# A change to a kernel

A Trainium2 kernel in raw Bass. Each change is traced through the code before it is run; then its result is given, and at the end why.

## The inputs

From the reference program:

~~~python
kernel_name = 'mk_xattn_ffn_d1_seqx_r4_41db5a'
~~~

The reference program's inputs, by name, type and shape:

~~~text
x: float32 [8, 256, 256]
ctx_1024: float32 [8, 120, 256]
mask_SxS2_bk1: bool [256, 120]
mask_BxS2_bf0: bool [8, 120]
L0_xattn_Wq: float32 [256, 256]
L0_xattn_bq: float32 [256]
L0_xattn_Wk: float32 [256, 256]
L0_xattn_bk: float32 [256]
L0_xattn_Wv: float32 [256, 256]
L0_xattn_bv: float32 [256]
L0_xattn_Wo: float32 [256, 256]
L0_xattn_bo: float32 [256]
L0_ffn_router_w: float32 [256, 8]
L0_ffn_router_b: float32 [8]
L0_ffn_expert_w: float32 [8, 256, 256]
L0_ffn_expert_b: float32 [8, 256]
~~~

## The kernel

This version passes the check below. Parts that the changes do not touch are left out, as marked.

~~~python
from contextlib import ExitStack
import concourse.bass as bass
from concourse import mybir
F32 = mybir.dt.float32
F32R = mybir.dt.float32r
BF16 = mybir.dt.bfloat16
U8 = mybir.dt.uint8
U32 = mybir.dt.uint32
ALU = mybir.AluOpType
ACT = mybir.ActivationFunctionType
AX_X = mybir.AxisListType.X
P = 128
BIG = float(2 ** 100)
EPS = 1e-5
def xattn_moe_kernel(nc, x, ctx_in, attn_mask, key_mask, Wq, bq, Wk, bk, Wv, bv, Wo, bo,
                     router_w, router_b, expert_w, expert_b, out):
    B, T, D = x.shape
    S = ctx_in.shape[1]
    E = router_w.shape[1]
    H = 16
    DK = D // H
    SCALE = 1.0 / float(DK) ** 0.5
    KC = D // P
    TH = T // P
    HC = H // KC
    G = 4
    NF = H // 2
    NM = TH * H // G
    NT = B * TH
    SB = B - 2
    NS = SB * TH
    NB = NS + E - 1
    EP = E // 2
    NU = TH * EP
    HR = 4
    es = ExitStack()
    scr_h = nc.dram_tensor("sorted_h", [NB * P, D], F32).ap()
    scr_y = nc.dram_tensor("sorted_y", [NB * P, D], F32).ap()
    with es:
        def sb(name, shape, dt=F32):
            return es.enter_context(nc.sbuf_tensor(name, shape, dt))
        def sem(name):
            return es.enter_context(nc.semaphore(name))
# ... lines 44 to 66 left out
        XR = B
# ... lines 68 to 92 left out
        PR = 4
# ... lines 94 to 112 left out
        j128 = sb("j128", [P, NS])
        jblk = sb("jblk", [P, NB])
        zer = sb("zer", [P, D])
        oh = sb("oh", [P, NT, E], BF16)
# ... lines 117 to 128 left out
        slot = sb("slot", [P, NS], U32)
        cmpb = sb("cmpb", [P, NB, E])
        bef = sb("bef", [P, NB])
        be = sb("be", [P, NB], mybir.dt.int32)
        hb, yb = e_nat[:, 0:HR, :], e_nat[:, HR:2 * HR, :]
        bH = sb("bH", [P, 2, KC, P], F32R)
# ... lines 135 to 146 left out
        ps = [es.enter_context(nc.psum_tensor(f"ps{i}", [P, 512], F32)) for i in range(8)]
        TR, PJ, OV = ps[0], ps[1], ps[7]
        MX = [ps[2], ps[3]]
        ST = [ps[4], ps[5]]
        RT = ps[6]
        RTk = RT[:, :].rearrange("p (k t) -> p k t", k=KC)
        TRk = TR[:, :].rearrange("p (k t) -> p k t", k=KC)
        PJk = PJ[:, :].rearrange("p (k t) -> p k t", k=KC)
        OVg = OV[:, :].rearrange("p (g t) -> p g t", g=2)
        WB = [MX[0], MX[1], ST[0], ST[1]]
        S_ = {}
        def s(name):
            if name not in S_:
                S_[name] = sem(name)
            return S_[name]
        for n in ("d_w d_e d_bias d_z d_c0 d_c1 d_k0 d_k1 d_out d_sc "
                  "c_pool c_dve p_w p_dn v_dn a_T a_dT a_w v_w a_e v_e "
                  "g_r1 g_r2 p_xT p_q p_cT p_k p_v p_st p_pv p_mx p_T p_ot p_on p_op p_hT p_lg p_lt p_dT p_bs p_y "
                  "a_xH a_qH a_cH a_kH a_kb a_exp a_onH a_hH a_lg a_le "
                  "v_ve1 v_xn v_xL v_qL v_cL v_kL v_kbL v_va v_tb v_mx v_ov v_on v_rd v_onL v_x1 v_ve2 v_hn v_hL v_lc v_lg v_dsp v_acc v_y "
                  "a_ov g_xbo v_cum v_rk a_r v_r p_rk v_be v_idx p_bT a_bH v_bL p_by a_y v_fin "
                  "dve").split() + [f"d_x{b}" for b in range(B)] + [f"d_hb{i}" for i in range(HR)] + [f"d_gy{i}" for i in range(NS)] + [f"d_ys{i}" for i in range(HR)]:
            s(n)
        block = es.enter_context(nc.Block())
        ITER = range(-2, B + 2)
        MAXIMA = [[0, 1], [2], [3], [4], [5], [6], [7], []]
        def hidden_buf(b):
            return (xH, xL) if b == B - 1 else (hH, hL)
        def unit(u):
            b, n = SB + u // NU, u % NU
            return b, n // TH, n % TH, (ST[0], ST[1], MX[0], MX[1])[u % 4]
        TURN = [MX[0][:, 0:D], ST[0][:, 0:D]]
        PROD = [MX[1][:, 0:D], ST[1][:, 0:D]]
        @block.sync
        def _(sp):
            def load(b):
                sp.dma_start(xr[:, b, :, :], x[b].rearrange("(h p) d -> p h d", p=P)).then_inc(s(f"d_x{b}"), 16)
                if b >= 2:
                    sp.wait_ge(s("p_cT"), b - 1)
                sp.dma_start(ctxs[:, b % 2, :], ctx_in[b]).then_inc(s(f"d_c{b % 2}"), 16)
                if b >= 2:
                    sp.wait_ge(s("v_tb"), b - 1)
                sp.dma_start(kp8[:, b % 2, :], key_mask[b].partition_broadcast(P)).then_inc(s(f"d_k{b % 2}"), 16)
            load(0)
            for i, w in enumerate((Wq, Wk, Wv, Wo)):
                sp.dma_start(w_nat[:, i, :, :], w.rearrange("(k p) d -> p k d", p=P)).then_inc(s("d_w"), 16)
            sp.dma_start(bq_c[:, :], bq.rearrange("(m p) -> p m", p=P), allow_slow_non_contiguous=True).then_inc(s("d_bias"), 16)
            sp.dma_start(bk_c[:, :], bk.rearrange("(m p) -> p m", p=P), allow_slow_non_contiguous=True).then_inc(s("d_bias"), 16)
            sp.dma_start(am8[:, :, :], attn_mask.rearrange("(h p) s -> p h s", p=P)).then_inc(s("d_bias"), 16)
            sp.dma_start(bo_b[:, :], bo.partition_broadcast(P)).then_inc(s("d_bias"), 16)
            sp.dma_start(bv_b[:, :], bv.partition_broadcast(P)).then_inc(s("d_bias"), 16)
            sp.dma_start(rb_b[:, :], router_b.partition_broadcast(P)).then_inc(s("d_bias"), 16)
            sp.dma_start(eb[:, :], expert_b).then_inc(s("d_bias"), 16)
            sp.dma_start(r_nat[:, :, :], router_w.rearrange("(k p) e -> p k e", p=P)).then_inc(s("d_bias"), 16)
            load(1)
            sp.dma_start(e_nat[:, :, :], expert_w.rearrange("e (k p) d -> k p e d", p=P)[0]).then_inc(s("d_e"), 16)
            sp.wait_ge(s("c_dve"), 3)
            sp.dma_start(scr_h.rearrange("(p n) d -> p n d", p=P),
                         zer[:, :].unsqueeze(1).to_broadcast([P, NB, D])).then_inc(s("d_z"), 16)
            load(2)
            load(3)
            sp.wait_ge(s("v_e"), 1)
            sp.dma_start(e_nat[:, :, :], expert_w.rearrange("e (k p) d -> k p e d", p=P)[1]).then_inc(s("d_e"), 16)
            for b in range(4, B):
                load(b)
            def load_block(j):
                if j >= HR:
                    sp.wait_ge(s("p_bT"), j - HR + 1)
                sp.dma_start(hb[:, j % HR, :], scr_h[j * P:(j + 1) * P, :]).then_inc(s(f"d_hb{j % HR}"), 16)
            def store_block(j):
                sp.wait_ge(s("a_y"), j + 1)
                sp.dma_start(scr_y[j * P:(j + 1) * P, :], yb[:, j % HR, :]).then_inc(s(f"d_ys{j % HR}"), 16)
            sp.wait_ge(s("v_e"), KC)
            sp.wait_ge(s("d_sc"), 16 * NS)
            for j in range(HR):
                load_block(j)
            for j in range(NB):
                if j + HR < NB:
                    load_block(j + HR)
                store_block(j)
            for t in list(range(NS, NT)) + list(range(NS)):
                if t < NS:
                    sp.wait_ge(s("v_fin"), t + 1)
                else:
                    sp.wait_ge(s("v_dn"), (t // TH - SB) * NU + (EP - 1) * TH + t % TH + 1)
                sp.dma_start(out[t // TH, (t % TH) * P:(t % TH + 1) * P, :], xr[:, t // TH, t % TH, :]).then_inc(s("d_out"), 16)
            sp.wait_ge(s("d_out"), 16 * NT)
        @block.gpsimd
        def _(pool):
# ... lines 236 to 246 left out
            pool.iota(j128[:, :], pattern=[[P, NS]], base=0, channel_multiplier=0,
                      allow_small_or_imprecise_dtypes=True).then_inc(c, 1)
            pool.iota(jblk[:, :], pattern=[[1, NB]], base=0, channel_multiplier=0,
                      allow_small_or_imprecise_dtypes=True).then_inc(c, 1)
            pool.wait_ge(c, 11)
# ... lines 252 to 267 left out
            def rsqrt1(b):
                pool.wait_ge(s("v_ve1"), b + 1)
                if b >= 1:
                    pool.wait_ge(s("v_xn"), b)
                pool.tensor_tensor(rs1[:, :], ve1[:, :], mhalf[:, :], ALU.pow).then_inc(s("g_r1"), 1)
            def add_bo(b):
                pool.wait_ge(s("v_xn"), b + 1)
                pool.tensor_tensor(xr[:, b, :, :], xr[:, b, :, :], bo_b[:, :].unsqueeze(1).to_broadcast([P, TH, D]),
                                   ALU.add).then_inc(s("g_xbo"), 1)
            def rsqrt2(b):
                pool.wait_ge(s("v_ve2"), b + 1)
                if b >= 1:
                    pool.wait_ge(s("v_hn"), b)
                pool.tensor_tensor(rs2[:, :], ve2[:, :], mhalf[:, :], ALU.pow).then_inc(s("g_r2"), 1)
            def scatter():
                pool.wait_ge(s("v_idx"), 1)
                pool.wait_ge(s("d_z"), 16)
                for t in range(NS):
                    pool.indirect_dma_start(scr_h, bass.IndirectOffsetOnAxis(ap=slot[:, t:t + 1], axis=0),
                                            hn[:, t, :], None).then_inc(s("d_sc"), 16)
            def gather():
                for i in range(HR):
                    pool.wait_ge(s(f"d_ys{i}"), 16 * len([j for j in range(NB) if j % HR == i]))
                for t in range(NS):
                    pool.indirect_dma_start(gy[:, t, :], None, scr_y,
                                            bass.IndirectOffsetOnAxis(ap=slot[:, t:t + 1], axis=0)).then_inc(s(f"d_gy{t}"), 16)
            rsqrt1(0)
            pool.wait_ge(s("d_bias"), 16 * 8)
            add_bo(0)
            for i in ITER:
                if 0 < i + 2 < B:
                    rsqrt1(i + 2)
                    add_bo(i + 2)
                if 0 <= i - 1 < B:
                    rsqrt2(i - 1)
                if i - 2 == SB - 1:
                    scatter()
            gather()
        def dense(i, f):
            if i == B:
                n = [0, 1, 2, 3, 4, 5, 6, 7, NU]
                return range(n[f], n[f + 1])
            return range(0)
        def dense_sum(i, f):
            if i == B:
                n = [0, 0, 0, 0, 0, 2, 4, 6, NU][f:f + 2]
                return range(n[0], n[1])
            return range(0)
        def steps(i, f):
            if i == B + 1:
                return range(2 * f, 2 * f + 2)
            return range(0)
        STEPS_LEFT = range(2 * NF, NB + 1)
        DENSE_LEFT = range(NU, 2 * NU)
        RTb = RT[:, 0:KC * T // 2].bitcast(BF16).rearrange("p (c t) -> p c t", c=KC)
        @block.tensor
        def _(pe):
            pe.wait_ge(s("c_pool"), 19)
            for i in range(4):
                pe.wait_ge(s("d_w"), 64)
                for kin in range(KC):
                    for ko in range(KC):
                        t = pe.transpose(WB[i][:, kin * D + ko * P:kin * D + (ko + 1) * P],
                                         w_nat[:, i, ko, kin * P:(kin + 1) * P], identf[:, :])
                t.then_inc(s("p_w"), 1)
            def three(out_ap, l, r):
                n = 0
                for k in range(KC):
                    for a, c in ((l[0], r[0]), (l[0], r[1]), (l[1], r[0])):
                        n += 1
                        t = pe.matmul(out_ap, a(k), c(k), start=(n == 1), stop=(n == 3 * KC))
                return t
            def turn4(src):
                for k in range(KC):
                    for h in range(TH):
                        t = pe.transpose(TRk[:, k, h * P:(h + 1) * P], src(h, k), identf[:, :])
                return t
            def a_ctx_turn(b):
                pe.wait_ge(s(f"d_c{b % 2}"), 16 * (b // 2 + 1))
                for k in range(KC):
                    t = pe.transpose(TR[:, k * S:(k + 1) * S], ctxs[:, b % 2, k * P:(k + 1) * P], identf[0:S, 0:S])
                t.then_inc(s("p_cT"), 1)
            def a_keys(b):
                pe.wait_ge(s("v_cL"), b + 1)
                for m in range(KC):
                    t = three(PJ[:, m * S:(m + 1) * S],
                              (lambda k: wH[:, 1, k, m * P:(m + 1) * P], lambda k: wL[:, 1, k, m * P:(m + 1) * P]),
                              (lambda k: cH[:, k, :], lambda k: cL[:, k, :]))
                t.then_inc(s("p_k"), 1)
            def a_values(b):
                t = three(TR[0:S, 0:D], (lambda k: cH[:, k, :], lambda k: cL[:, k, :]),
                          (lambda k: wH[:, 2, k, :], lambda k: wL[:, 2, k, :]))
                t.then_inc(s("p_v"), 1)
            def a_x_turn(b):
                pe.wait_ge(s("v_xn"), b + 1)
                turn4(lambda h, k: xn[:, h, k * P:(k + 1) * P]).then_inc(s("p_xT"), 1)
            def a_queries(b):
                pe.wait_ge(s("v_xL"), b + 1)
                for m in range(KC):
                    t = three(PJk[:, m, :],
                              (lambda k: wH[:, 0, k, m * P:(m + 1) * P], lambda k: wL[:, 0, k, m * P:(m + 1) * P]),
                              (lambda k: xH[:, k, :], lambda k: xL[:, k, :]))
                t.then_inc(s("p_q"), 1)
            def mx(b, i):
# ... lines 372 to 377 left out
                if n >= 2:
                    pe.wait_ge(s("v_mx"), n - 1)
                o = MX[i % 2][:, 0:G * S]
                hd = c * HC + q * G
                pe.matmul(o, qH[:, b % 3, c, h * P:(h + 1) * P], kbH[:, b % 3, hd:hd + G, :], start=True, stop=False)
                pe.matmul(o, identb[:, :], tb[:, b % 2, h, c, 0:S].unsqueeze(1).to_broadcast([P, G, S]),
                          start=False, stop=True).then_inc(s("p_mx"), 1)
            def turn_bias(b):
                pe.wait_ge(s("v_mx"), NM * (b + 1))
                for c in range(KC):
                    for h in range(TH):
                        t = pe.transpose(RTb[:, c, h * P:(h + 1) * P], tb[:, b % 2, h, c, :], identb[:, :])
                t.then_inc(s("p_T"), 1)
            def st(b, f):
                n = NF * b + f
                if f == 0:
                    pe.wait_ge(s("a_T"), b + 1)
# ... lines 395 to 398 left out
                for j in range(2):
                    hd = 2 * f + j
                    c = hd // HC
                    o = ST[f % 2][0:S, j * T:(j + 1) * T]
                    pe.matmul(o, kbH[:, b % 3, hd, :], qH[:, b % 3, c, :], start=True, stop=False)
                    pe.matmul(o, kbL[:, b % 2, hd, :], qH[:, b % 3, c, :], start=False, stop=False)
# ... lines 405 to 407 left out
            def pv(b, g):
                pe.wait_ge(s("a_exp"), NF * b + 2 * g + 2)
                pe.wait_ge(s("v_va"), b + 1)
                if g % 2 == 0 and (b or g):
                    pe.wait_ge(s("a_ov"), 2 * b + g // 2)
                for j in range(G):
                    hd = G * g + j
                    t = pe.matmul(OVg[32 * j:32 * j + 32, g % 2, :], va[:, b % 3, hd, :, :],
                                  pr[:, (hd // 2) % PR, hd % 2, :], start=True, stop=True)
                t.then_inc(s("p_pv"), 1)
            def c_out_turn(b):
                pe.wait_ge(s("a_ov"), 2 * b + 2)
                for h, bank in enumerate((TR, PJ)):
                    if h == 0:
                        read("v_va", b + 3)
                        read("v_hL", b - 1)
                    else:
                        read("v_kL", b + 3)
                    for g in range(H // G):
                        t = pe.transpose(bank[:, g * P:(g + 1) * P], ou[:, g, h * P:(h + 1) * P], identf[:, :])
                    t.then_inc(s("p_ot"), 1)
            def c_norm_turn(b):
                pe.wait_ge(s("v_on"), TH * (b + 1))
                turn4(lambda h, k: on[:, h, k * P:(k + 1) * P]).then_inc(s("p_on"), 1)
            def c_project(b):
                pe.wait_ge(s("v_onL"), b + 1)
                for h in range(TH):
                    t = three(PJk[:, h, :],
                              (lambda k: oH[:, k, h * P:(h + 1) * P], lambda k: oL[:, k, h * P:(h + 1) * P]),
                              (lambda k: wH[:, 3, k, :], lambda k: wL[:, 3, k, :]))
                t.then_inc(s("p_op"), 1)
            def c_hidden_turn(b):
                pe.wait_ge(s("v_hn"), b + 1)
                turn4(lambda h, k: hn[:, TH * b + h, k * P:(k + 1) * P]).then_inc(s("p_hT"), 1)
            def c_logits(b):
                pe.wait_ge(s("v_hL"), b + 1)
                hi, lo = hidden_buf(b)
                t = three(RT[0:E, 0:T], (lambda k: rH[:, k, :], lambda k: rL[:, k, :]),
                          (lambda k: hi[:, k, :], lambda k: lo[:, k, :]))
                t.then_inc(s("p_lg"), 1)
            def r_turn(b):
                pe.wait_ge(s("a_lg"), b + 1)
                for h in range(TH):
                    t = pe.transpose(RT[:, h * E:(h + 1) * E], lgT[:, h * P:(h + 1) * P], identf[0:E, 0:E])
                t.then_inc(s("p_lt"), 1)
            def r_gates_turn(b):
                pe.wait_ge(s("v_dsp"), b + 1)
                for h in range(TH):
                    t = pe.transpose(RT[0:E, h * P:(h + 1) * P], dsp[:, b % 2, h, :], identf[:, :])
                t.then_inc(s("p_dT"), 1)
            def r_bias(b):
                for h in range(TH):
                    t = pe.matmul(RTk[:, h, :], dT[:, h * P:(h + 1) * P], eb[:, :], start=True, stop=True)
                t.then_inc(s("p_bs"), 1)
            def r_ranks():
                n = NS * E
                pe.matmul(RT[:, 0:n], utri[:, :], oh[:, 0:NS, :], start=True, stop=False)
                pe.matmul(RT[:, 0:n], onesb[:, :], cum[:, 0:NS, :], start=False, stop=True)
                pe.matmul(RT[:, n:n + E], onesb[:, :], cum[:, NS, :], start=True, stop=True).then_inc(s("p_rk"), 1)
            experts = {}
            def block_step(j):
                if j < NB:
                    if j == 0:
                        pe.wait_ge(s("v_be"), 1)
                        pe.wait_ge(s("v_dn"), NU)
                    experts[j] = pe.value_load(be[0:1, j:j + 1], min_val=0, max_val=E - 1)
                    pe.wait_ge(s(f"d_hb{j % HR}"), 16 * (j // HR + 1))
                    if j >= 2:
                        pe.wait_ge(s("v_bL"), j - 1)
                    for k in range(KC):
                        t = pe.transpose(TURN[j % 2][:, k * P:(k + 1) * P], hb[:, j % HR, k * P:(k + 1) * P], identf[:, :])
                    t.then_inc(s("p_bT"), 1)
                if j >= 1:
                    m = j - 1
                    e = experts.pop(m)
                    pe.wait_ge(s("v_bL"), m + 1)
                    if m >= 2:
                        pe.wait_ge(s("a_y"), m - 1)
                    three(PROD[m % 2].rearrange("p (o d) -> p o d", o=1),
                          (lambda k: bH[:, m % 2, k, :], lambda k: bL[:, m % 2, k, :]),
                          (lambda k: eH[:, k, bass.ds(e, 1), :], lambda k: eL[:, k, bass.ds(e, 1), :])).then_inc(s("p_by"), 1)
            def dense_unit(u):
                b, p, h, bank = unit(u)
                if u == 0:
                    pe.wait_ge(s("v_e"), KC)
                if u % NU == 0:
                    pe.wait_ge(s("v_hL"), b + 1)
                if u == 0:
                    pe.wait_ge(s("a_exp"), NF * B)
                if u >= 4:
                    pe.wait_ge(s("v_dn"), u - 3)
                if u == NU:
                    pe.wait_ge(s("a_y"), NB)
                hi, lo = hidden_buf(b)
                three(bank[:, :].rearrange("p (e d) -> p e d", e=2),
                      (lambda k: hi[:, k, h * P:(h + 1) * P], lambda k: lo[:, k, h * P:(h + 1) * P]),
                      (lambda k: eH[:, k, 2 * p:2 * p + 2, :], lambda k: eL[:, k, 2 * p:2 * p + 2, :])).then_inc(s("p_dn"), 1)
            def read(name, b, per=1):
                if 0 <= b < B:
                    pe.wait_ge(s(name), per * (b + 1))
            a_ctx_turn(0)
            for i in ITER:
                A, M, C, R = i + 2, i + 1, i - 1, i - 2
                isA, isM, isS, isC, isR = (0 <= n < B for n in (A, M, i, C, R))
                for f in range(NF):
                    if isS and f:
                        st(i, f)
                    if isM:
                        for n in MAXIMA[f]:
                            mx(M, n)
                    if f == 0:
                        if isC:
                            pv(C, 3)
                        if isA:
                            read("v_x1", R)
                            read("v_qL", M)
                            if i == -2:
# ... lines 525 to 528 left out
                    if f == 1:
                        if isA:
                            read("v_hL", R)
                            a_values(A)
                        if isR:
# ... lines 534 to 543 left out
                    if f == 3:
                        if isS:
                            pv(i, 0)
                        if isA:
                            read("v_va", A)
                            if isC:
                                pe.wait_ge(s("v_on"), TH * C + 1)
                            a_x_turn(A)
                    if f == 4:
                        if isC:
                            read("v_xL", A)
                            c_norm_turn(C)
                        if isA:
                            read("v_kL", A)
                            a_queries(A)
                    if f == 5:
                        if isS:
                            pv(i, 1)
                        if isC:
                            read("v_qL", A)
                            c_project(C)
                        if isR:
                            r_gates_turn(R)
                    if f == 6:
                        if i + 3 < B:
                            read("v_onL", C)
                            read("v_xL", A)
                            a_ctx_turn(i + 3)
                        if isR:
                            pe.wait_ge(s("a_dT"), R + 1)
                            if R == SB - 1:
                                r_ranks()
                                pe.wait_ge(s("v_rk"), 1)
                            r_bias(R)
                    if f == 7:
                        if isC:
                            read("v_cL", i + 3)
                            c_hidden_turn(C)
                        if isM:
                            read("v_acc", R)
                            turn_bias(M)
                        if isS:
                            pv(i, 2)
                    for u in dense(i, f):
                        dense_unit(u)
                    for j in steps(i, f):
                        block_step(j)
            for j in STEPS_LEFT:
                block_step(j)
            for u in DENSE_LEFT:
                dense_unit(u)
        @block.scalar
        def _(act):
            for i in range(4):
                act.wait_ge(s("p_w"), i + 1)
                act.activation(wH[:, i, :, :], WB[i][:, :], ACT.Copy).then_inc(s("a_w"), 1)
            def block_part(j):
                if j < NB:
                    act.wait_ge(s("p_bT"), j + 1)
                    if j >= 2:
                        act.wait_ge(s("p_by"), j - 1)
                    act.activation(bH[:, j % 2, :, :], TURN[j % 2], ACT.Copy).then_inc(s("a_bH"), 1)
                if j >= 1:
                    m = j - 1
                    act.wait_ge(s("p_by"), m + 1)
                    if m >= HR:
                        act.wait_ge(s(f"d_ys{m % HR}"), 16 * (m // HR))
                    act.activation(yb[:, m % HR, :], PROD[m % 2], ACT.Copy).then_inc(s("a_y"), 1)
            def exp(b, f):
                n = NF * b + f
                act.wait_ge(s("p_st"), n + 1)
                if n >= PR:
                    act.wait_ge(s("p_pv"), (n - PR) // 2 + 1)
                act.activation(pr[:, f % PR, :, :], ST[f % 2][0:S, :], ACT.Exp, scale=SCALE).then_inc(s("a_exp"), 1)
            def out_copy(b, half):
                act.wait_ge(s("p_pv"), 4 * b + 2 * half + 2)
                if b >= 1:
                    act.wait_ge(s("p_ot"), TH * b)
                act.activation(ou[:, 2 * half:2 * half + 2, :], OVg, ACT.Copy).then_inc(s("a_ov"), 1)
            def ctx_high(b):
                act.wait_ge(s("p_cT"), b + 1)
                if b >= 1:
                    act.wait_ge(s("p_v"), b)
                act.activation(cH[:, :, :], TR[:, 0:KC * S], ACT.Copy).then_inc(s("a_cH"), 1)
            def keys_high(b):
                act.wait_ge(s("p_k"), b + 1)
                if b >= 1:
                    act.wait_ge(s("v_kL"), b)
                    act.wait_ge(s("a_kb"), b)
                for m in range(KC):
                    act.activation(kH[:, m, :], PJ[:, m * S:(m + 1) * S], ACT.Identity,
                                   bias=bk_c[:, m:m + 1]).then_inc(s("a_kH"), 1)
            def keys_masked(b, n0, n1):
                if n0 == 0:
                    act.wait_ge(s("a_kH"), KC * (b + 1))
                    if b >= 3:
                        act.wait_ge(s("p_st"), NF * (b - 2))
                for h in range(n0, n1):
                    a = act.activation(kbH[:, b % 3, h, :], kH[:, h // HC, :].bitcast(F32), ACT.Copy,
                                       scale=ind[:, h % HC:h % HC + 1])
                if n1 == H:
                    a.then_inc(s("a_kb"), 1)
            def x_high(b):
                act.wait_ge(s("p_xT"), b + 1)
                if b >= 1:
                    act.wait_ge(s("p_q"), b)
                act.activation(xH[:, :, :], TR[:, :], ACT.Copy).then_inc(s("a_xH"), 1)
            def queries_high(b):
                act.wait_ge(s("p_q"), b + 1)
                for m in range(KC):
                    act.activation(qH[:, b % 3, m, :], PJk[:, m, :], ACT.Identity,
                                   bias=bq_c[:, m:m + 1]).then_inc(s("a_qH"), 1)
            def gate_exp(b):
                act.wait_ge(s("v_lc"), b + 1)
                act.activation(le[:, :, :], lc[:, :, :], ACT.Exp).then_inc(s("a_le"), 1)
            def norm_high(b):
                act.wait_ge(s("p_on"), b + 1)
                if b >= 1:
                    act.wait_ge(s("p_op"), b)
                act.activation(oH[:, :, :], TR[:, :], ACT.Copy).then_inc(s("a_onH"), 1)
            def hidden_high(b):
                act.wait_ge(s("p_hT"), b + 1)
                if b >= 1:
                    act.wait_ge(s("p_lg"), b)
                act.activation(hidden_buf(b)[0][:, :, :], TR[:, :], ACT.Copy).then_inc(s("a_hH"), 1)
            def bias_copy(b):
                act.wait_ge(s("p_T"), b + 1)
                if b >= 2:
                    act.wait_ge(s("p_st"), NF * (b - 1))
                act.activation(tT[:, b % 2, :, :], RTb, ACT.Copy).then_inc(s("a_T"), 1)
            def gates_copy(b):
                act.wait_ge(s("p_dT"), b + 1)
                act.activation(dT[:, :], RT[0:E, 0:T], ACT.Copy).then_inc(s("a_dT"), 1)
            def logits_copy(b):
                act.wait_ge(s("p_lg"), b + 1)
                act.activation(lgT[:, :], RT[0:E, 0:T], ACT.Copy).then_inc(s("a_lg"), 1)
            act.wait_ge(s("d_bias"), 16 * 8)
            act.wait_ge(s("c_pool"), 19)
            ctx_high(0)
            MASKED = [0, 0, 3, 6, 9, 12, 15, H, H]
            for i in ITER:
                A, M, C, R = i + 2, i + 1, i - 1, i - 2
                isA, isM, isS, isC, isR = (0 <= n < B for n in (A, M, i, C, R))
                for f in range(NF):
                    if f == 0:
                        if isC:
                            out_copy(C, 1)
                        if isA:
                            keys_high(A)
                    if isS:
                        exp(i, f)
                    if f == 1 and isR:
                        logits_copy(R)
                    if f == 3 and isA:
                        x_high(A)
                    if f == 4:
                        if isR:
                            gate_exp(R)
                        if isC:
                            norm_high(C)
                        if isA:
                            queries_high(A)
                    if f == 5:
                        if isS:
                            out_copy(i, 0)
                        if isR:
                            gates_copy(R)
                    if f == 6 and i + 3 < B:
                        ctx_high(i + 3)
                    if f == 7:
                        if isC:
                            hidden_high(C)
                        if isM:
                            bias_copy(M)
                    if isA and MASKED[f + 1] > MASKED[f]:
                        keys_masked(A, MASKED[f], MASKED[f + 1])
                    for j in steps(i, f):
                        block_part(j)
                if i == -1:
                    act.activation(rH[:, :, :], r_nat[:, :, :], ACT.Copy).then_inc(s("a_r"), 1)
                if i in (0, 2):
                    k = i // 2
                    act.wait_ge(s("d_e"), 16 * (k + 1))
                    act.activation(eH[:, k, :, :], e_nat[:, :, :], ACT.Copy).then_inc(s("a_e"), 1)
            for j in STEPS_LEFT:
                block_part(j)
        @block.vector
        def _(v):
            cnt = [0]
            def link(ins):
                cnt[0] += 1
                ins.then_inc(s("dve"), 1)
                v.wait_ge(s("dve"), cnt[0])
            v.memset(zer[:, :], 0.0).then_inc(s("c_dve"), 1)
            v.memset(va[:, :, :, 1, :], 1.0).then_inc(s("c_dve"), 1)
            v.memset(cum[:, :, :], 0.0).then_inc(s("c_dve"), 1)
            v.wait_ge(s("c_pool"), 19)
            def ln_stats(src, stt, mvt, vet, name):
                for h in range(TH):
                    i = v.bn_stats(stt[:, h, :], src(h))
# ... lines 744 to 748 left out
            def ln1_stats(b):
                v.wait_ge(s(f"d_x{b}"), 16)
                if b >= 1:
                    v.wait_ge(s("g_r1"), b)
                ln_stats(lambda h: xr[:, b, h, :], st1, mv1, ve1, "v_ve1")
# ... lines 754 to 761 left out
            def ctx_low(bn):
                v.wait_ge(s("a_cH"), bn + 1)
                v.tensor_tensor(cL[:, :, :], TR[:, 0:KC * S].rearrange("p (k s) -> p k s", k=KC),
                                cH[:, :, :].bitcast(F32), ALU.subtract).then_inc(s("v_cL"), 1)
            def keys_values(bn):
                pn = bn % 3
                v.wait_ge(s("a_kH"), KC * (bn + 1))
                for m in range(KC):
                    i = v.scalar_tensor_tensor(out=kL[:, bn % 2, m, :], in0=PJ[:, m * S:(m + 1) * S],
                                               scalar=bk_c[:, m:m + 1], in1=kH[:, m, :].bitcast(F32),
                                               op0=ALU.add, op1=ALU.subtract)
                i.then_inc(s("v_kL"), 1)
                v.wait_ge(s("p_v"), bn + 1)
                if bn >= 3:
                    v.wait_ge(s("p_pv"), 4 * (bn - 2))
                v.tensor_tensor(va[:, pn, :, 0, :], TR[0:S, 0:D].rearrange("p (h d) -> p h d", h=H),
                                bv_b[0:S, :].rearrange("p (h d) -> p h d", h=H), ALU.add).then_inc(s("v_va"), 1)
            def keys_low(bn):
                v.wait_ge(s("v_kL"), bn + 1)
                if bn >= 2:
                    v.wait_ge(s("p_st"), NF * (bn - 1))
                for m in range(KC):
                    i = v.tensor_tensor(kbL[:, bn % 2, m * HC:(m + 1) * HC, :],
# ... lines 785 to 787 left out
            def mask_bias(bn):
                pn = bn % 2
                v.wait_ge(s(f"d_k{pn}"), 16 * (bn // 2 + 1))
                if bn >= 2:
                    v.wait_ge(s("p_T"), bn - 1)
                for c in range(KC):
                    i = v.scalar_tensor_tensor(out=tb[:, pn, :, c, 0:S],
                                               in0=kp8[:, pn, :].unsqueeze(1).to_broadcast([P, TH, S]),
                                               scalar=-BIG, in1=attnb[:, :, :], op0=ALU.mult, op1=ALU.add)
                i.then_inc(s("v_tb"), 1)
                v.wait_ge(s("v_tb"), bn + 1)
                link(v.tensor_reduce(mb[:, :], tb[:, pn, :, 0, 0:S], AX_X, ALU.max))
                link(v.tensor_scalar(mg[:, :], mb[:, :], -1.0, None, ALU.is_ge))
                link(v.reciprocal(mr[:, :], mg[:, :]))
                link(v.tensor_tensor(nanf[:, bn % 4, :], mg[:, :], mr[:, :], ALU.mult))
            def x_low(bn):
                v.wait_ge(s("a_xH"), bn + 1)
                v.tensor_tensor(xL[:, :, :], TRk, xH[:, :, :].bitcast(F32), ALU.subtract).then_inc(s("v_xL"), 1)
            def queries_low(bn):
                pn = bn % 3
                v.wait_ge(s("a_qH"), KC * (bn + 1))
                if bn >= 3:
                    v.wait_ge(s("p_st"), NF * (bn - 2))
                for m in range(KC):
                    i = v.scalar_tensor_tensor(out=qL[:, pn, m, :], in0=PJk[:, m, :], scalar=bq_c[:, m:m + 1],
                                               in1=qH[:, pn, m, :].bitcast(F32), op0=ALU.add, op1=ALU.subtract)
                i.then_inc(s("v_qL"), 1)
            def route_logits(b):
                v.wait_ge(s("p_lt"), b + 1)
                link(v.tensor_tensor(lg[:, :, :], RT[:, 0:TH * E].rearrange("p (h e) -> p h e", h=TH),
                                     rb_b[:, :].unsqueeze(1).to_broadcast([P, TH, E]), ALU.add))
                for h in range(TH):
                    i = v.max(mx8[:, h, :], lg[:, h, :])
                link(i)
                v.tensor_tensor(lc[:, :, :], lg[:, :, :], mx8[:, :, 0:1].to_broadcast([P, TH, E]),
                                ALU.subtract).then_inc(s("v_lc"), 1)
                for h in range(TH):
                    i = v.max_index(ix8[:, h, :], mx8[:, h, :], lg[:, h, :])
                link(i)
                link(v.tensor_copy(ixf[:, :], ix8[:, :, 0]))
            def route_choice(b):
                for h in range(TH):
                    i = v.tensor_scalar(oh[:, TH * b + h, :], iota8[:, :], ixf[:, h:h + 1], None, ALU.is_equal)
                link(i)
                if b < SB:
                    for h in range(TH):
                        t = TH * b + h
                        link(v.tensor_tensor(cum[:, t + 1, :], cum[:, t, :], oh[:, t, :], ALU.add))
                v.wait_ge(s("a_le"), b + 1)
                link(v.tensor_reduce(sm[:, :], le[:, :, :], AX_X, ALU.add))
                link(v.reciprocal(gts[:, TH * b:TH * b + TH], sm[:, :]))
                for h in range(TH):
                    i = v.tensor_scalar(dsp[:, b % 2, h, :], oh[:, TH * b + h, :], gts[:, TH * b + h:TH * b + h + 1], None, ALU.mult)
                i.then_inc(s("v_dsp"), 1)
            def add_bias(b):
                v.wait_ge(s("p_bs"), b + 1)
                v.tensor_tensor(xr[:, b, :, :], xr[:, b, :, :], RTk, ALU.add).then_inc(s("v_acc"), 1)
            def ranks_copy():
                v.wait_ge(s("p_rk"), 1)
                v.tensor_copy(tot[:, :], RT[:, NS * E:NS * E + E])
                v.tensor_copy(rk[:, :, :], RT[:, 0:NS * E].rearrange("p (t e) -> p t e", t=NS)).then_inc(s("v_rk"), 1)
            def places():
                v.wait_ge(s("v_rk"), 1)
                link(v.tensor_tensor(cmpn[:, :, :], tot[:, :].unsqueeze(2).to_broadcast([P, E, NS]),
                                     j128[:, :].unsqueeze(1).to_broadcast([P, E, NS]), ALU.is_gt))
                link(v.tensor_reduce(nblk[:, :], cmpn[:, :, :], AX_X, ALU.add))
                link(v.tensor_tensor(trin[:, :, :], tri8[:, :, :], nblk[:, :].unsqueeze(1).to_broadcast([P, E, E]), ALU.mult))
                link(v.tensor_reduce(sbk[:, :], trin[:, :, :], AX_X, ALU.add))
                v.tensor_scalar(base[:, :], sbk[:, :], float(P), None, ALU.mult)
                link(v.tensor_tensor(endb[:, :], sbk[:, :], nblk[:, :], ALU.add))
                link(v.tensor_tensor(rk2[:, :, :], rk[:, :, :], base[:, :].unsqueeze(1).to_broadcast([P, NS, E]), ALU.add))
                link(v.tensor_tensor(rk[:, :, :], rk2[:, :, :], oh[:, 0:NS, :], ALU.mult))
                link(v.tensor_reduce(slotf[:, :], rk[:, :, :], AX_X, ALU.add))
                v.tensor_copy(slot[:, :], slotf[:, :]).then_inc(s("v_idx"), 1)
                link(v.tensor_tensor(cmpb[:, :, :], endb[:, :].unsqueeze(1).to_broadcast([P, NB, E]),
                                     jblk[:, :].unsqueeze(2).to_broadcast([P, NB, E]), ALU.is_le))
                link(v.tensor_reduce(bef[:, :], cmpb[:, :, :], AX_X, ALU.add))
                v.tensor_scalar(be[:, :], bef[:, :], float(E - 1), None, ALU.min).then_inc(s("v_be"), 1)
            def maxima(b, i):
                h, c, q = i // 4, (i // 2) % 2, i % 2
                v.wait_ge(s("p_mx"), NM * b + i + 1)
                v.tensor_reduce(tb[:, b % 2, h, c, S + q * G:S + (q + 1) * G],
                                MX[i % 2][:, 0:G * S].rearrange("p (g s) -> p g s", g=G),
                                AX_X, ALU.max, negate=True).then_inc(s("v_mx"), 1)
            def normalise(b):
                if b >= 1:
                    v.wait_ge(s("p_on"), b)
                for h, bank in enumerate((TR, PJ)):
                    v.wait_ge(s("p_ot"), TH * b + h + 1)
                    o4 = bank[:, :].rearrange("p (n z d) -> p n z d", n=H, z=2)
                    link(v.reciprocal(rd[:, h, :], o4[:, :, 1, 0]))
                    link(v.tensor_scalar(rdn[:, h, :], rd[:, h, :], nanf[:, b % 4, h:h + 1], None, ALU.mult))
# ... lines 880 to 882 left out
            def norm_low(b):
                v.wait_ge(s("a_onH"), b + 1)
                v.tensor_tensor(oL[:, :, :], TRk, oH[:, :, :].bitcast(F32), ALU.subtract).then_inc(s("v_onL"), 1)
            def residual(b):
                v.wait_ge(s("p_op"), b + 1)
                v.wait_ge(s("g_xbo"), b + 1)
                v.tensor_tensor(xr[:, b, :, :], xr[:, b, :, :], PJk, ALU.add).then_inc(s("v_x1"), 1)
                v.wait_ge(s("v_x1"), b + 1)
                if b >= 1:
                    v.wait_ge(s("g_r2"), b)
                ln_stats(lambda h: xr[:, b, h, :], st2, mv2, ve2, "v_ve2")
            def hidden(b):
                v.wait_ge(s("g_r2"), b + 1)
                for h in range(TH):
                    ins = v.tensor_scalar(hn[:, TH * b + h, :], xr[:, b, h, :], mv2[:, h, 0:1], rs2[:, h:h + 1],
                                          ALU.subtract, ALU.mult)
                ins.then_inc(s("v_hn"), 1)
            def hidden_low(b):
                v.wait_ge(s("a_hH"), b + 1)
                hi, lo = hidden_buf(b)
                v.tensor_tensor(lo[:, :, :], TRk, hi[:, :, :].bitcast(F32), ALU.subtract).then_inc(s("v_hL"), 1)
            def block_part(j):
                if j < NB:
                    v.wait_ge(s("a_bH"), j + 1)
                    v.tensor_tensor(bL[:, j % 2, :, :], TURN[j % 2].rearrange("p (k t) -> p k t", k=KC),
                                    bH[:, j % 2, :, :].bitcast(F32), ALU.subtract).then_inc(s("v_bL"), 1)
            def dense_part(u):
                b, p, h, bank = unit(u)
                v.wait_ge(s("v_dsp"), b + 1)
                v.wait_ge(s("p_dn"), u + 1)
                for e in range(2):
                    i = v.scalar_tensor_tensor(out=xr[:, b, h, :], in0=bank[:, e * D:(e + 1) * D],
                                               scalar=dsp[:, b % 2, h, 2 * p + e:2 * p + e + 1],
                                               in1=xr[:, b, h, :], op0=ALU.mult, op1=ALU.add)
                    if e == 0:
                        link(i)
                i.then_inc(s("v_dn"), 1)
                v.wait_ge(s("v_dn"), u + 1)
            def finish(t):
                v.wait_ge(s(f"d_gy{t}"), 16)
                b, h = t // TH, t % TH
                v.scalar_tensor_tensor(out=xr[:, b, h, :], in0=gy[:, t, :], scalar=gts[:, t:t + 1],
                                       in1=xr[:, b, h, :], op0=ALU.mult, op1=ALU.add).then_inc(s("v_fin"), 1)
# ... lines 926 to 935 left out
            for i in ITER:
                A, M, C, R = i + 2, i + 1, i - 1, i - 2
                isA, isM, isS, isC, isR = (0 <= n < B for n in (A, M, i, C, R))
                for f in range(NF):
                    if f == 0 and isR:
                        hidden_low(R)
                    if f == 4 and isA:
                        x_low(A)
                    if f == 5:
                        if isC:
                            norm_low(C)
                        if isA:
                            queries_low(A)
                    if f == 6 and isC:
                        residual(C)
                    if isM:
                        for n in MAXIMA[f]:
                            maxima(M, n)
                    if f == 0 and isM:
                        keys_low(M)
                    if f == 1 and isA:
                        keys_values(A)
                        if A:
                            ln1_stats(A)
                    if f == 2:
                        if A and isA:
                            ln1_apply(A)
                        if isC:
                            normalise(C)
                    if f == 3 and isR:
                        route_logits(R)
                    if f == 4 and isR:
                        route_choice(R)
                    if f == 5 and isA:
                        mask_bias(A)
                    if f == 6 and R == SB - 1:
                        ranks_copy()
                    if f == 7:
                        if i + 3 < B:
                            ctx_low(i + 3)
                        if isC:
                            hidden(C)
                        if isR:
                            add_bias(R)
                            v.wait_ge(s("v_acc"), R + 1)
                        if R == SB - 1:
                            places()
                    for u in dense_sum(i, f):
                        dense_part(u)
                    for j in steps(i, f):
                        block_part(j)
                if i == -1:
                    v.wait_ge(s("a_r"), 1)
                    v.tensor_tensor(rL[:, :, :], r_nat[:, :, :], rH[:, :, :].bitcast(F32), ALU.subtract).then_inc(s("v_r"), 1)
                if i in (0, 2):
                    k = i // 2
                    v.wait_ge(s("a_e"), k + 1)
                    v.tensor_tensor(eL[:, k, :, :], e_nat[:, :, :], eH[:, k, :, :].bitcast(F32),
                                    ALU.subtract).then_inc(s("v_e"), 1)
            for j in STEPS_LEFT:
                block_part(j)
            for u in DENSE_LEFT:
                dense_part(u)
            for t in range(NS):
                finish(t)
_INS = ['x', 'ctx_1024', 'mask_SxS2_bk1', 'mask_BxS2_bf0', 'L0_xattn_Wq', 'L0_xattn_bq', 'L0_xattn_Wk',
        'L0_xattn_bk', 'L0_xattn_Wv', 'L0_xattn_bv', 'L0_xattn_Wo', 'L0_xattn_bo', 'L0_ffn_router_w',
        'L0_ffn_router_b', 'L0_ffn_expert_w', 'L0_ffn_expert_b']
_OUTS = [((8, 256, 256), 'float32')]
def kernel(**inputs):
    import numpy as _np
    import concourse.bacc as _bacc
    from concourse import mybir as _mybir
    from concourse.bass_utils import run_bass_kernel_spmd as _run
    nc = _bacc.Bacc("TRN2", target_bir_lowering=False, num_devices=1)
    arrays, args = {}, []
    for name in _INS:
        a = _np.ascontiguousarray(inputs[name])
        arrays[f"in_{name}_dram"] = a
        args.append(nc.dram_tensor(f"in_{name}_dram", a.shape, _mybir.dt.from_np(a.dtype), kind="ExternalInput").ap())
    for i, (shape, dtype) in enumerate(_OUTS):
        dt = _mybir.dt.from_np(_np.dtype(dtype))
        args.append(nc.dram_tensor(f"out_{i}_dram", shape, dt, kind="ExternalOutput").ap())
    xattn_moe_kernel(nc, *args)
    r = _run(nc, [arrays], core_ids=[0])
    return r.results[0]["out_0_dram"]
~~~

## The check

Each version is built for the chip and then run in the instruction-level simulator with its race detector on. The run must end, and the outputs must be finite and agree with the reference within bounds. A version can fail by a data race, a semaphore race, a deadlock, NaN or inf, wrong values, a read of memory that it has not written, or a refusal by the build. The simulator fills memory that was never written with NaN and refuses most reads of bytes that still belong to an earlier tile. The race detector takes semaphore waits and drains, with what follows from them, as order. Queue order serves between TensorE's matmuls and transposes, except in the row-tile case below; on another engine it does not order a compute instruction's write after an earlier compute instruction's read, whatever the distance. It also counts as data races, when nothing orders them, two engines on one PSUM bank and 32-partition quadrant, reads included; two matmuls from different row tiles of one tiling mode into one bank and quadrant; and two Pool instructions in which different Q7 cores both read or both write the same 16 partitions, the cores being counted from each operand's start partition. A wait on an engine's compute instruction covers its earlier compute instructions. Most reads of SBUF or PSUM bytes last written under another tensor's name are refused, padding included.

## Change 1, to the kernel above

~~~diff
--- before.py
+++ after.py
@@ -172,11 +172,12 @@
         MAXIMA = [[0, 1], [2], [3], [4], [5], [6], [7], []]
         def hidden_buf(b):
             return (xH, xL) if b == B - 1 else (hH, hL)
+        UB = [OV, ST[0], ST[1]] + [OV] * (NU - 3) + [(OV, PJ, TR)[n % 3] for n in range(NU)]
         def unit(u):
             b, n = SB + u // NU, u % NU
-            return b, n // TH, n % TH, (ST[0], ST[1], MX[0], MX[1])[u % 4]
-        TURN = [MX[0][:, 0:D], ST[0][:, 0:D]]
-        PROD = [MX[1][:, 0:D], ST[1][:, 0:D]]
+            return b, n // TH, n % TH, UB[u]
+        TURN = [MX[0][:, 0:D], MX[1][:, 0:D]]
+        PROD = [ST[0][:, 0:D], ST[1][:, 0:D]]
         @block.sync
         def _(sp):
             def load(b):
@@ -303,22 +304,16 @@
                 if i - 2 == SB - 1:
                     scatter()
             gather()
-        def dense(i, f):
-            if i == B:
-                n = [0, 1, 2, 3, 4, 5, 6, 7, NU]
-                return range(n[f], n[f + 1])
-            return range(0)
-        def dense_sum(i, f):
-            if i == B:
-                n = [0, 0, 0, 0, 0, 2, 4, 6, NU][f:f + 2]
-                return range(n[0], n[1])
-            return range(0)
-        def steps(i, f):
-            if i == B + 1:
-                return range(2 * f, 2 * f + 2)
-            return range(0)
-        STEPS_LEFT = range(2 * NF, NB + 1)
-        DENSE_LEFT = range(NU, 2 * NU)
+        DENSE = {B: [[], [0], [1], [2], [], [3], [4], [5]],
+                 B + 1: [[6], [7], [8], [9], [10], [11], [12], [13]]}
+        SUMS = {B: [[], [], [], [], [0], [1, 2], [3], [4]],
+                B + 1: [[5], [6], [7], [], [8], [9, 10], [11], [12]]}
+        STEPS = {B: [[], [], [], [0], [1, 2], [3, 4], [5, 6], [7, 8]],
+                 B + 1: [[9, 10], [11, 12], [13, 14], [15, 16], [17, 18], [19], [], []]}
+        def at(table, i, f):
+            return table[i][f] if i in table else []
+        def left(table, n):
+            return range(max(sum(table[B + 1], [])) + 1, n)
         RTb = RT[:, 0:KC * T // 2].bitcast(BF16).rearrange("p (c t) -> p c t", c=KC)
         @block.tensor
         def _(pe):
@@ -469,7 +464,6 @@
                 if j < NB:
                     if j == 0:
                         pe.wait_ge(s("v_be"), 1)
-                        pe.wait_ge(s("v_dn"), NU)
                     experts[j] = pe.value_load(be[0:1, j:j + 1], min_val=0, max_val=E - 1)
                     pe.wait_ge(s(f"d_hb{j % HR}"), 16 * (j // HR + 1))
                     if j >= 2:
@@ -481,6 +475,8 @@
                     m = j - 1
                     e = experts.pop(m)
                     pe.wait_ge(s("v_bL"), m + 1)
+                    if m == 0:
+                        pe.wait_ge(s("v_dn"), 3)
                     if m >= 2:
                         pe.wait_ge(s("a_y"), m - 1)
                     three(PROD[m % 2].rearrange("p (o d) -> p o d", o=1),
@@ -494,10 +490,14 @@
                     pe.wait_ge(s("v_hL"), b + 1)
                 if u == 0:
                     pe.wait_ge(s("a_exp"), NF * B)
-                if u >= 4:
-                    pe.wait_ge(s("v_dn"), u - 3)
-                if u == NU:
-                    pe.wait_ge(s("a_y"), NB)
+                    pe.wait_ge(s("a_ov"), 2 * B)
+                if bank is PJ:
+                    pe.wait_ge(s("v_x1"), B)
+                if bank is TR:
+                    pe.wait_ge(s("v_hL"), B)
+                before = [w for w in range(u) if UB[w] is bank]
+                if before:
+                    pe.wait_ge(s("v_dn"), before[-1] + 1)
                 hi, lo = hidden_buf(b)
                 three(bank[:, :].rearrange("p (e d) -> p e d", e=2),
                       (lambda k: hi[:, k, h * P:(h + 1) * P], lambda k: lo[:, k, h * P:(h + 1) * P]),
@@ -562,6 +562,10 @@
                         if isC:
                             read("v_qL", A)
                             c_project(C)
+                        if R == SB - 1:
+                            pe.wait_ge(s("v_dsp"), R + 1)
+                            r_ranks()
+                            pe.wait_ge(s("v_rk"), 1)
                         if isR:
                             r_gates_turn(R)
                     if f == 6:
@@ -571,9 +575,6 @@
                             a_ctx_turn(i + 3)
                         if isR:
                             pe.wait_ge(s("a_dT"), R + 1)
-                            if R == SB - 1:
-                                r_ranks()
-                                pe.wait_ge(s("v_rk"), 1)
                             r_bias(R)
                     if f == 7:
                         if isC:
@@ -584,13 +585,13 @@
                             turn_bias(M)
                         if isS:
                             pv(i, 2)
-                    for u in dense(i, f):
+                    for u in at(DENSE, i, f):
                         dense_unit(u)
-                    for j in steps(i, f):
+                    for j in at(STEPS, i, f):
                         block_step(j)
-            for j in STEPS_LEFT:
+            for j in left(STEPS, NB + 1):
                 block_step(j)
-            for u in DENSE_LEFT:
+            for u in left(DENSE, 2 * NU):
                 dense_unit(u)
         @block.scalar
         def _(act):
@@ -680,6 +681,7 @@
             act.wait_ge(s("d_bias"), 16 * 8)
             act.wait_ge(s("c_pool"), 19)
             ctx_high(0)
+            EARLY = [0, 0, 6, 10, 13, H, H, H, H]
             MASKED = [0, 0, 3, 6, 9, 12, 15, H, H]
             for i in ITER:
                 A, M, C, R = i + 2, i + 1, i - 1, i - 2
@@ -715,9 +717,10 @@
                             hidden_high(C)
                         if isM:
                             bias_copy(M)
-                    if isA and MASKED[f + 1] > MASKED[f]:
-                        keys_masked(A, MASKED[f], MASKED[f + 1])
-                    for j in steps(i, f):
+                    masked = EARLY if i < 0 else MASKED
+                    if isA and masked[f + 1] > masked[f]:
+                        keys_masked(A, masked[f], masked[f + 1])
+                    for j in at(STEPS, i, f):
                         block_part(j)
                 if i == -1:
                     act.activation(rH[:, :, :], r_nat[:, :, :], ACT.Copy).then_inc(s("a_r"), 1)
@@ -725,7 +728,7 @@
                     k = i // 2
                     act.wait_ge(s("d_e"), 16 * (k + 1))
                     act.activation(eH[:, k, :, :], e_nat[:, :, :], ACT.Copy).then_inc(s("a_e"), 1)
-            for j in STEPS_LEFT:
+            for j in left(STEPS, NB + 1):
                 block_part(j)
         @block.vector
         def _(v):
@@ -948,6 +951,8 @@
                             queries_low(A)
                     if f == 6 and isC:
                         residual(C)
+                    if f == 6 and R == SB - 1:
+                        places()
                     if isM:
                         for n in MAXIMA[f]:
                             maxima(M, n)
@@ -966,9 +971,9 @@
                         route_logits(R)
                     if f == 4 and isR:
                         route_choice(R)
-                    if f == 5 and isA:
+                    if f == (5 if i >= 0 else 2) and isA:
                         mask_bias(A)
-                    if f == 6 and R == SB - 1:
+                    if f == 5 and R == SB - 1:
                         ranks_copy()
                     if f == 7:
                         if i + 3 < B:
@@ -978,11 +983,9 @@
                         if isR:
                             add_bias(R)
                             v.wait_ge(s("v_acc"), R + 1)
-                        if R == SB - 1:
-                            places()
-                    for u in dense_sum(i, f):
+                    for u in at(SUMS, i, f):
                         dense_part(u)
-                    for j in steps(i, f):
+                    for j in at(STEPS, i, f):
                         block_part(j)
                 if i == -1:
                     v.wait_ge(s("a_r"), 1)
@@ -992,9 +995,9 @@
                     v.wait_ge(s("a_e"), k + 1)
                     v.tensor_tensor(eL[:, k, :, :], e_nat[:, :, :], eH[:, k, :, :].bitcast(F32),
                                     ALU.subtract).then_inc(s("v_e"), 1)
-            for j in STEPS_LEFT:
+            for j in left(STEPS, NB + 1):
                 block_part(j)
-            for u in DENSE_LEFT:
+            for u in left(SUMS, 2 * NU):
                 dense_part(u)
             for t in range(NS):
                 finish(t)
~~~

### Trace

1. The diff in order.
- `UB`: dense units move to OV, ST0, ST1, OV×5, then OV/PJ/TR in turn. `TURN` becomes MX0/MX1 and `PROD` becomes ST0/ST1.
- `dense`, `dense_sum`, `steps` and the two leftover ranges become the tables `DENSE`, `SUMS`, `STEPS`, with `at` and `left`.
- `block_step`: the wait `v_dn >= NU` at j == 0 goes; `v_dn >= 3` at m == 0 comes.
- `dense_unit`: the waits `u - 3` and `a_y >= NB` go; waits on `a_ov`, `v_x1`, `v_hL` and the bank's previous unit come.
- `r_ranks` (bank RT) moves from f = 6 to f = 5, behind a wait on `v_dsp`.
- ACT: `EARLY` masks keys sooner while i < 0.
- DVE: `places` moves to f = 6, `mask_bias` to f = 2 for i < 0, `ranks_copy` to f = 5.

2. Constants. The output shape gives B = 8, T = D = 256, so TH = KC = 2, NF = 8, SB = 6 and NS = 12. The names `iota8` and `tri8` point to E = 8, giving EP = 4, NU = 8, NB = 19. `STEPS` ends at 19, which equals NB, so `left(STEPS, 20)` is empty. `DENSE` ends at 13, leaving units 14 and 15. `SUMS` ends at 12, leaving 13 to 15. Every unit and step is covered once on each engine.

3. Does the moved `r_ranks` overwrite RT while it is still read? At i = 7, R = 5, and PE waits `v_dsp >= 6`. `route_choice(5)` raises that after `route_logits(5)` has read RT on DVE, and after `oh` and `cum` are written. PE then waits `v_rk >= 1` before `r_gates_turn` writes RT. DVE reaches `ranks_copy` in the same f = 5, after `norm_low(6)`, which needs `a_onH` from ACT at f = 4. `places` at f = 6 waits `v_rk`, which covers both copies. This ordering closes.

4. `mask_bias` at f = 2 for A = 0 and 1 writes tb slots 0 and 1, with waits on `d_k0`/`d_k1`. The first readers, `mx(0, ..)` and `mx(1, ..)`, come an iteration later. The producer of `attnb` lies in left-out lines, so no finding rests there. `EARLY` runs 0–6, 6–10, 10–13, 13–16 at f = 1..4; `a_kb` is raised once, at n1 == H. Closed.

5. First accesses of the new banks at i = 8. Unit 0 writes OV at f = 1. Its last reader is `out_copy(7, 1)`, and `a_ov >= 16` covers it: two increments for each of 8 batches, the last one issued by ACT at i = 8, f = 0. Units 1 and 2 write ST0 and ST1, last read by `exp(7, 6)` and `exp(7, 7)`; `a_exp >= 64` at u == 0 covers both. Step 0 writes MX0, last read by `maxima(7, ..)`; PE waited `v_mx >= NM * 8` in `turn_bias(7)` at i = 6. No bank conflict here.

6. Step 0 at i = 8, f = 3 needs `v_be` and `d_hb0`. `places` raises `v_idx` and `v_be` at i = 7. Pool scatters at its i = 7, after `rsqrt2(6)`, which needs `residual(6)`; DVE issues that just before `places`. SP then loads four blocks into `hb`. PE passes step 0, raising `p_bT` to 1; ACT raises `a_bH` to 1 and DVE raises `v_bL` to 1. This part proceeds.

7. Now f = 4 of i = 8, where all three engines run `STEPS[8][4] = [1, 2]`. `SUMS[8]` places unit 0 at f = 4 and units 1, 2 at f = 5. Can the new wait `if m == 0: pe.wait_ge(s("v_dn"), 3)` be met?
- PE, `block_step(1)`: the transposes into MX1 raise `p_bT` to 2. Then m = 0: `v_bL >= 1` holds, and PE waits for `v_dn >= 3`. The transposes of step 2 come only after this product.
- DVE at f = 4: `route_choice(6)`, then `dense_part(0)` with `p_dn >= 1` already met, so `v_dn` = 1. Next `block_part(1)`: `a_bH >= 2` is met by ACT after `p_bT` = 2. Next `block_part(2)`: it waits `a_bH >= 3`.
- ACT at f = 4: `block_part(1)` performs the bH copy, raising `a_bH` to 2, then waits `p_by >= 1` for m = 0. That is the product PE is holding back. `block_part(2)` would in addition need `p_bT >= 3` and `p_by >= 1`.

8. Could another increment break the ring? `v_dn` is raised only at the end of `dense_part`, once per unit. Value 3 needs `dense_part(1)` and `dense_part(2)`, which DVE issues at f = 5, after its f = 4 loop `for j in at(STEPS, i, f): block_part(j)`. The order within an f is sums first, then steps, but units 1 and 2 belong to the following f, so that order does not help. DVE's wait is in its own stream and blocks everything behind it.

9. The ring with values: PE holds at `v_dn >= 3` (value 1); ACT holds at `p_by >= 1` (value 0); DVE holds at `a_bH >= 3` (value 2). PE needs DVE's f = 5, DVE needs ACT's third high copy, and ACT needs PE's first product. No timing alters this, since each wait follows program order on its engine. The Trainium skill's overview states that each engine has its own instruction stream and synchronises only through semaphores, so no other path releases one of the three.

10. The remaining places, briefly. PJ is guarded by `v_x1 >= 8` and TR by `v_hL >= 8`, their last readers. ST0 as `PROD[0]` needs dense units 1 and 2 summed, which is what `v_dn >= 3` protects; the guard is right for the bank but cannot be reached under the SUMS schedule. Units 3 onwards are behind the stall.

11. Weighing: the moved ranks, the masks and the first bank reuses are ordered by waits. The stall at i = 8, f = 4 is certain on every schedule, and nothing traced before it fails. The run is expected to stop with PE, ACT and DVE waiting on each other.

Verdict before the run: it deadlocks (chance of passing: 3 in 100).

### Result

The version deadlocked.

~~~text
DeadlockException: Deadlock detected!
simulate(): machine quiescent with 8 timeline(s) still parked — deadlock:
  Core 0: PE waits for DVE, DVE waits for ACT, ACT waits for PE.
  Core 0: PE is stuck at I-4987 (FusedRegOps, just before kernel.py:333): v_dn (Sem114) is 1 and must be >= 3. DVE I-4782 (TensorScalarPtr, kernel.py:917) would add 1, but comes 4 instructions after I-4775, where DVE is stuck; 14 more instructions would add to it.
  Core 0: DVE is stuck at I-4775 (TensorTensor, kernel.py:910): a_bH (Sem184) is 2 and must be >= 3. ACT I-3704 (Activation, kernel.py:606) would add 1, but comes 2 instructions after I-3701, where ACT is stuck; 16 more instructions would add to it.
  Core 0: ACT is stuck at I-3701 (Activation, kernel.py:612): p_by (Sem186) is 0 and must be >= 1. PE I-2302 (Matmult, kernel.py:333) would add 1, but comes 9 instructions after I-4987, where PE is stuck; 18 more instructions would add to it.
  Core 0: PL is stuck at I-342 (EventSemaphore, just before kernel.py:282): v_ve2 (Sem166) is 7 and must be >= 8. DVE I-4805 (TensorScalarPtr, kernel.py:751) would add 1, but comes 18 instructions after I-4775, where DVE is stuck.
  Core 0: SP is stuck at I-114 (DMACopy, kernel.py:219): a_y (Sem187) is 0 and must be >= 1. ACT I-3701 (Activation, kernel.py:612) would add 1, but ACT is stuck at it; 18 more instructions would add to it.
~~~

## Trying a fix

Steps 7 to 9 found it: PE at v_dn 1 of 3, DVE at a_bH 2 of 3, ACT at p_by 0 of 1. Repair: sum units 1 and 2 at f = 4, ahead of DVE's block parts, keeping the guard on ST0 and ST1; p_dn is 3 by f = 3.

~~~diff
--- before.py
+++ after.py
@@ -307,5 +307,5 @@
         DENSE = {B: [[], [0], [1], [2], [], [3], [4], [5]],
                  B + 1: [[6], [7], [8], [9], [10], [11], [12], [13]]}
-        SUMS = {B: [[], [], [], [], [0], [1, 2], [3], [4]],
+        SUMS = {B: [[], [], [], [], [0, 1, 2], [], [3], [4]],
                 B + 1: [[5], [6], [7], [], [8], [9, 10], [11], [12]]}
         STEPS = {B: [[], [], [], [0], [1, 2], [3, 4], [5, 6], [7, 8]],
~~~

PE issues units 0 to 2 before step 0, and `route_choice(6)` precedes the sums, so DVE can bring v_dn to 3 before `block_part(1)`. Later bank waits name sums placed at or before the same f: unit 4 needs sum 3, unit 8 needs sum 7, unit 12 needs sum 9. No further ring appears in the printed lines. The remaining risk is a race in the reused banks or in buffers declared in left-out lines, which the stall would have hidden. Chance of passing: 87 in 100.

The patched version passed the check.

The run confirms that with sums 0 to 2 at f = 4 the ring is gone and that the buffers in left-out lines brought no fault; it was not run on a chip. The patch cures the order and keeps the guard. It gives up DVE's `block_part(1)` going ahead of sums 1 and 2. `block_part(2)` could not go ahead of them in any case, since under the guard it needs the product that waits for both sums. Moving steps 1 and 2 to f = 5 of `STEPS`, where sums also precede steps, looks like another place; no run tested it.

## Why change 1 failed

The rule comes from code and message: each engine runs its stream in order, so a wait must not hold back what its own increments stand behind. Before the change the sums of units 0 to 7 sat in `i == B` and the steps began at `B + 1`. The Trainium skill's hang page lists an unsatisfiable set of semaphore waits as a cause of hangs, so a chip would hang likewise (not run).

The trace in hindsight. The forecast was right. Step 7 decided it, by running f = 4 on three engines and finding units 1 and 2 at f = 5, and step 9's values are the message's. Two side statements are inexact. Step 10 says that ST0 as `PROD[0]` needs units 1 and 2 summed, but `UB` puts unit 2 in ST1: ST0 needs only unit 1, and the count 3 also covers ST1 as `PROD[1]`. With a count of 2 the ring would be the same, since `v_dn` is 1. Step 4 calls `mx` the first reader of `tb`, but the `tensor_reduce` in `mask_bias` reads it first, behind its own wait on `v_tb`; that order holds too. Step 2 took E = 8 from the names `iota8` and `tri8`; the message bears it out, since `v_dn` has 1 + 1 + 14 = 16 = 2 * NU increments and `p_by` 1 + 18 = 19 = NB. Step 4 left the producer of `attnb` to left-out lines, and nothing rested on it. The patched version passed, so the parts that step 11 called ordered, and the units behind the stall, hold under the check.

To carry over. When a semaphore wait is added to one engine's step in a hand-made schedule, find the table slot where the other engine raises that count, and check that nothing earlier in that engine's stream waits, directly or through a third engine, for the step being held or for anything behind it.
